# A change to a kernel

A Trainium2 kernel in Tile for eight cores. Each change is traced through the code before it is run; then its result is given, and at the end why.

## The inputs

From the reference program:

~~~python
kernel_name = 'mk_seq_preln_d1_jaxref_r8_94be7d'
_drawn_inputs = setup_float32
def setup_float32(seed: int=0):
    np.random.seed(seed)
    _w = jnp.asarray
    def _L0_attn_setup():
        import jax, jax.numpy as jnp
        import numpy as np
        D_MODEL = 128
        NUM_HEADS = 16
        DEPTH = D_MODEL // NUM_HEADS
        def _split_heads(t, B, S):
            return t.reshape(B, S, NUM_HEADS, DEPTH).transpose(0, 2, 1, 3)
        key = jax.random.key(0)
        ks = jax.random.split(key, 5)
        B, S = (2, 256)
        scale = 1.0 / np.sqrt(D_MODEL)
        return {'x': jax.random.normal(ks[0], (B, S, D_MODEL), dtype=jnp.float32), 'wq': jax.random.normal(ks[1], (D_MODEL, D_MODEL), dtype=jnp.float32) * scale, 'wk': jax.random.normal(ks[2], (D_MODEL, D_MODEL), dtype=jnp.float32) * scale, 'wv': jax.random.normal(ks[3], (D_MODEL, D_MODEL), dtype=jnp.float32) * scale, 'wo': jax.random.normal(ks[4], (D_MODEL, D_MODEL), dtype=jnp.float32) * scale, 'bo': jnp.zeros((D_MODEL,), dtype=jnp.float32)}
    _L0_attn_in = _L0_attn_setup()
    def _L0_ffn_setup():
        import jax, jax.numpy as jnp
        import numpy as np
        TOP_K = 2
        def _mlp(x, w_fc, w_proj):
            return jnp.square(jax.nn.relu(x @ w_fc.T)) @ w_proj.T
        key = jax.random.key(0)
        ks = jax.random.split(key, 6)
        B, S, D, E = (4, 256, 128, 8)
        d_ff = 4 * D
        x = jax.random.normal(ks[0], (B, S, D), dtype=jnp.float32)
        router_w = jax.random.normal(ks[1], (E, D), dtype=jnp.float32) * 0.02
        w_fc = jax.random.normal(ks[2], (E, d_ff, D), dtype=jnp.float32) * 0.02
        w_proj = jax.random.normal(ks[3], (E, D, d_ff), dtype=jnp.float32) * 0.02
        shared_fc = jax.random.normal(ks[4], (d_ff, D), dtype=jnp.float32) * 0.02
        shared_proj = jax.random.normal(ks[5], (D, d_ff), dtype=jnp.float32) * 0.02
        return {'x': x, 'router_w': router_w, 'w_fc': w_fc, 'w_proj': w_proj, 'shared_fc': shared_fc, 'shared_proj': shared_proj}
    _L0_ffn_in = _L0_ffn_setup()
    _d = {'L0_attn_x': _L0_attn_in['x'], 'L0_attn_wq': _L0_attn_in['wq'], 'L0_attn_wk': _L0_attn_in['wk'], 'L0_attn_wv': _L0_attn_in['wv'], 'L0_attn_wo': _L0_attn_in['wo'], 'L0_attn_bo': _L0_attn_in['bo'], 'L0_ffn_router_w': _L0_ffn_in['router_w'], 'L0_ffn_w_fc': _L0_ffn_in['w_fc'], 'L0_ffn_w_proj': _L0_ffn_in['w_proj'], 'L0_ffn_shared_fc': _L0_ffn_in['shared_fc'], 'L0_ffn_shared_proj': _L0_ffn_in['shared_proj']}
    _x0 = _d['L0_attn_x']
    _d['L0_attn_x'] = jax.random.normal(jax.random.fold_in(jax.random.key(0), 1), (32, 256, 128), dtype=_x0.dtype)
    del _x0
    return _d
def setup_float32(seed=0):
    import zlib
    import numpy as np
    out = dict(_drawn_inputs(seed))
    spreads = {'L0_attn_bo': (0.0, 0.1)}
    factors = {'L0_ffn_router_w': 3.234, 'L0_ffn_w_fc': 3.116, 'L0_ffn_w_proj': 2.854}
    for name, (base, spread) in spreads.items():
        noise = np.random.default_rng([zlib.crc32(name.encode()), seed]).standard_normal(out[name].shape)
        drawn = base * np.exp(spread * noise) if base else spread * noise
        out[name] = jnp.asarray(drawn.astype(out[name].dtype))
    for name, factor in factors.items():
        out[name] = (out[name] * factor).astype(out[name].dtype)
    return out
def setup_inputs():
    return {k: jnp.asarray(v).astype(jnp.bfloat16) for k, v in setup_float32(0).items()}
~~~

## The kernel

This version passes the check below. Lines that stand in the diff are not repeated here, as marked.

~~~python
from concourse import bass, mybir
from concourse.libnrt import PhysicalAddress, get_dma_mask_from_physical, logical_to_physical_core_id
from concourse.masks import make_identity
BF = mybir.dt.bfloat16
F32 = mybir.dt.float32
ACTF = mybir.ActivationFunctionType
ALU = mybir.AluOpType
AX = mybir.AxisListType
NB = 4
D = 128
E = 8
SCALE = 1.0 / (8.0 ** 0.5)
MAX_SCHATTEN = (80.0 * 8.0 ** 0.5 / 128.0) ** 8
def input_shard_spec():
    cores = ("core_a", "core_b", "hbm")
    return {
        "L0_attn_x": (cores, None, None),
        "L0_ffn_w_fc": (cores, None, None),
        "L0_ffn_w_proj": (cores, None, None),
    }
def _rank0_sends(nc, tc, cc, dst, src, sem, out):
    for arm in tc.SwitchCoreId([mybir.EngineType.Pool, mybir.EngineType.SP], n=128):
        me = arm.logical % 8
        base = arm.logical - me
        root = _phys(base)
        if me:
            cc.remote_dma(dst[:, me], src, remote_sem=sem, pid=root.pnc, routing_id=root.rid,
                          dma_engine_mask=_mask(arm.logical, base))
        else:
            total = sum(bin(_mask(base + r, base)).count("1") for r in range(1, 8))
            nc.sync.dma_start(out=out[:, 0], in_=src)
# ... lines 32 to 37 stand in the diff
    return get_dma_mask_from_physical(logical_to_physical_core_id(src), logical_to_physical_core_id(dst))
def kernel(tc, ins, outs):
    nc = tc.nc
    x, out = ins["L0_attn_x"], outs[0]
    with (
        tc.sbuf_pool(name="const", bufs=1) as cp,
        tc.sbuf_pool(name="work", bufs=2) as wp,
        tc.sbuf_pool(name="hid", bufs=4) as hp,
        tc.psum_pool(name="big", bufs=2) as pb,
        tc.psum_pool(name="acc", bufs=1) as pa,
        tc.tile_pool(name="dram", bufs=2, space=bass.MemoryType.DRAM) as dp,
    ):
        nc.scalar.preload_act_table_set("natural_log_exp_and_others")
        x_sb = cp.tile([128, NB, 2, D], BF, name="x_sb")
        wts = {}
        for n in ("wq", "wk", "wv", "wo"):
            wts[n] = cp.tile([D, D], BF, name=n)
        bo_b = cp.tile([128, D], BF, name="bo_b")
        rw = cp.tile([E, D], BF, name="rw")
        fc_nat = cp.tile([128, 2, 4, D], BF, name="fc_nat")
        pj_nat = cp.tile([128, 2, 512], BF, name="pj_nat")
        def ldw(eng, n):
            eng.dma_start(out=wts[n][:], in_=ins["L0_attn_" + n][:, :])
        nc.sync.dma_start(out=x_sb[:, 0], in_=x[0].rearrange("(p t) d -> p t d", t=2))
        ldw(nc.scalar, "wk")
        ldw(nc.sync, "wq")
        ldw(nc.scalar, "wv")
        ident = cp.tile([128, 128], BF, name="ident")
        make_identity(nc, ident[:])
        for b in range(1, NB):
            nc.sync.dma_start(out=x_sb[:, b], in_=x[b].rearrange("(p t) d -> p t d", t=2))
        nc.scalar.dma_start(out=fc_nat[:, 0], in_=ins["L0_ffn_w_fc"][0].rearrange("(p c) d -> p c d", c=4))
        nc.scalar.dma_start(out=pj_nat[:, 0], in_=ins["L0_ffn_w_proj"][0])
        nc.sync.dma_start(out=bo_b[:], in_=ins["L0_attn_bo"][None, :].to_broadcast([128, D]))
        ldw(nc.sync, "wo")
        nc.sync.dma_start(out=rw[:], in_=ins["L0_ffn_router_w"][:, :])
        nc.sync.dma_start(out=fc_nat[:, 1], in_=ins["L0_ffn_shared_fc"].rearrange("(p c) d -> p c d", c=4))
        nc.sync.dma_start(out=pj_nat[:, 1], in_=ins["L0_ffn_shared_proj"][:, :])
        eps = cp.tile([128, 1], F32, name="eps")
        nc.gpsimd.memset(eps[:], 1e-5)
        wqp = cp.tile([128, 2, 2, 128], BF, name="wqp")
        wkp = cp.tile([128, 2, 128], BF, name="wkp")
        nc.gpsimd.memset(wqp[:], 0.0)
        nc.gpsimd.memset(wkp[:], 0.0)
        wq4 = wts["wq"][:].rearrange("p (T g j d) -> p T g j d", T=2, g=4, j=2)
        wk4 = wts["wk"][:].rearrange("p (T gj d) -> p T gj d", T=2, d=8)
        wqp4 = wqp[:].rearrange("p T j (g jj d) -> p T j g jj d", g=4, jj=2)
        kbi = cp.tile([128, 1], F32, name="kbi")
        def consts():
            for j in range(2):
                nc.vector.tensor_copy(out=wqp4[:, :, j, :, j, 0:8], in_=wq4[:, :, :, j, :])
            nc.vector.tensor_copy(out=wkp[:].rearrange("p T (gj d) -> p T gj d", d=16)[:, :, :, 0:8], in_=wk4)
            nc.vector.reduce_sum(out=kbi[:], in_=ident[:].rearrange("p (a c) -> p a c", c=16)[:, :, 8], axis=AX.X)
        vm = cp.tile([128, NB, 2, 16, 9], BF, name="vm")
        nc.gpsimd.memset(vm[:, :, :, :, 8:9], 1.0)
        xb = cp.tile([128, NB, 2, D], F32, name="xb")
        rwT = cp.tile([D, E], BF, name="rwT")
        xnT = cp.tile([128, NB, 2, 128], BF, name="xnT")
        kT = cp.tile([128, 2, NB * 256], BF, name="kT")
        qT = cp.tile([128, 2, 2, NB * 256], BF, name="qT")
        wmine = cp.tile([128, 2, 1024], BF, name="wmine")
        wall = cp.tile([128, 8, 1024], BF, name="wall")
        def fcT(e, c):
            return (wmine[:, 1] if e == E else wall[:, e])[:, c * 128:(c + 1) * 128]
        def pjT(e, c):
            return (wmine[:, 1] if e == E else wall[:, e])[:, 512 + c * 128:512 + (c + 1) * 128]
        every = [cp.tile([128, 8, 2 * D], BF, name=f"every{b}") for b in range(NB)]
        def layernorm(src, dst, nt, tag, apply=nc.vector):
            st = wp.tile([128, nt, 6], F32, tag=tag + "st", name="st")
            mv = wp.tile([128, nt, 2], F32, tag=tag + "mv", name="mv")
            for t in range(nt):
                nc.vector.bn_stats(out=st[:, t], in_=src[:, t])
                nc.vector.bn_aggr(out=mv[:, t], in_=st[:, t])
            rs = wp.tile([128, nt], F32, tag=tag + "rs", name="rs")
            nc.scalar.activation(out=rs[:], in_=mv[:, :, 1], func=ACTF.Ln, bias=eps[:])
            nc.scalar.activation(out=rs[:], in_=rs[:], func=ACTF.Exp, scale=-0.5)
            for t in range(nt):
                apply.tensor_scalar(out=dst[:, t], in0=src[:, t], scalar1=mv[:, t, 0:1], scalar2=rs[:, t:t + 1],
                                        op0=ALU.subtract, op1=ALU.mult)
        xns = {}
        banks = ["m1", "m2", "yp"]
        def bank_tile(name):
            banks.append(banks.pop(0))
            return pa.tile([128, 512], F32, tag=banks[-1], name=name)
# ... lines 122 to 239 stand in the diff
            dl = wp.tile([128, 2, E], F32, tag="dl", name="dl")
# ... lines 241 to 319 stand in the diff
        nc.vector.memset(warm[:], 0.0)
        wps = pa.tile([128, 512], F32, tag="m0", name="wps")
        for _ in range(10):
            nc.tensor.matmul(wps[:], lhsT=warm[:, 0:128], rhs=warm[:], start=True, stop=True)
# ... lines 324 to 355 stand in the diff
        flags = []
        def true_max_shift(b):
            qs = wp.tile([128, 2, 2, 256], BF, tag="qs", name="qs", bufs=1)
            ks = wp.tile([128, 2, 256], BF, tag="ks", name="ks", bufs=1)
            nc.vector.tensor_copy(out=qs[:], in_=qT[:, :, :, bass.ds(b * 256, 256)])
            nc.vector.tensor_copy(out=ks[:], in_=kT[:, :, bass.ds(b * 256, 256)])
            for qt in range(2):
                qsl = slice(qt * 128, qt * 128 + 128)
                mt = wp.tile([128, 2, 2, 128], BF, tag="mt", name="mt")
                nc.vector.memset(mt[:], 0.0)
                for gp in range(2):
                    for j in range(2):
                        sc = pb.tile([128, 2, 2, 256], F32, tag="big", name="sc")
                        for gg in range(2):
                            gr = 2 * gp + gg
                            rows = slice(32 * gr, 32 * gr + 32)
                            for T in range(2):
                                nc.tensor.matmul(sc[:, gg, T], lhsT=qs[rows, T, j, qsl], rhs=ks[rows, T],
                                                 start=True, stop=True, tile_position=(32 * gr, 0))
                        mx = wp.tile([128, 2, 2], F32, tag="rmx", name="rmx")
                        nc.vector.reduce_max(out=mx[:], in_=sc[:], axis=AX.X)
                        for gg in range(2):
                            col = 32 * (2 * gp + gg) + 16 * j + 8
                            nc.vector.tensor_scalar(out=mt[:, :, j, col], in0=mx[:, gg], scalar1=-1.0, scalar2=None, op0=ALU.mult)
                tp = pb.tile([128, 4, 256], F32, tag="big", name="mtp")
                tpv = tp[:].rearrange("p a n -> p (a n)").bitcast(BF)[:, 0:512].rearrange("p (T j n) -> p T j n", T=2, j=2)
                for T in range(2):
                    for j in range(2):
                        nc.tensor.transpose(tpv[:, T, j], mt[:, T, j], ident[:])
                nc.vector.tensor_add(out=qs[:, :, :, qsl], in0=qs[:, :, :, qsl], in1=tpv)
# ... lines 386 to 401 stand in the diff
                cw.wait_inc(cw.sems[0], inc, acquire=[wall[:]])
# ... lines 403 to 472 stand in the diff
~~~

## The check

Each version is built for the chip and then run in the instruction-level simulator with its race detector on. The run must end, and the outputs must be finite and agree with the reference within bounds. A version can fail by a data race, a semaphore race, a deadlock, NaN or inf, wrong values, a read of memory that it has not written, or a refusal by the build. The simulator fills memory that was never written with NaN and refuses most reads of bytes that still belong to an earlier tile. Tile gives a tile its slot at its first write; tiles of one tag take their slots in the order in which the code first writes them, while other ready work may be reordered; a deadlock over slots is found when the kernel is built.

## Change 1, to the kernel above

~~~diff
--- before.py
+++ after.py
@@ -32,6 +32,71 @@
             cc.wait_entry_barrier(synchronizes=[dst[:]])
             cc.wait_inc(sem, total, acquire=[dst[:]])
             nc.sync.dma_start(out=out[:, 1:8], in_=dst[:, 1:8])
+class Step:
+    def __init__(self, eng, dur=0.0, cols=0, alt=0.0, after=(), sig=None, alloc=None, free=None, idle=None, lat=0.2):
+        self.eng, self.dur, self.cols, self.alt, self.after, self.sig = eng, dur, cols, alt, after, sig
+        self.alloc, self.free, self.idle, self.lat = alloc, free, idle, lat
+def _list_schedule(tasks, engines, slots, signals, warm_at):
+    live = []
+    for n, (prio, gen) in enumerate(tasks):
+        live.append([prio, n, gen, next(gen), 0.0, None])
+    held = {k: 0 for k in slots}
+    stop = set()
+    while live:
+        best = None
+        for task in live:
+            prio, n, _, st, ready, prev = task
+            if any(a not in signals for a in st.after):
+                continue
+            t = max([ready] + [signals[a] + st.lat for a in st.after])
+            if st.idle:
+                stop.add(st.idle)
+                if held.get(st.idle, 0):
+                    continue
+            elif st.alloc and st.alloc.split(":")[-1] in stop and ":" in st.alloc:
+                continue
+            if st.alloc:
+                pool = slots[st.alloc.split(":")[0]]
+                if not pool:
+                    continue
+                t = max(t, min(pool))
+            for k, opt in enumerate(st.eng.split("|")):
+                es = opt.split("+")
+                start = max([t] + [engines[e] for e in es])
+                dur = st.cols * (0.833 if start < warm_at else 0.513) / 1000 if st.cols else (st.alt if k else st.dur)
+                key = (round(start, 1), prio, k, n)
+                if k and best and best[1] is task and best[3] + best[4] <= start + dur + 0.3:
+                    continue
+                if best is None or key < best[0]:
+                    best = (key, task, es, start, dur)
+        if best is None:
+            raise RuntimeError("no step can run: " + str([(t[3].eng, t[3].after, t[3].alloc) for t in live][:6]))
+        _, task, es, start, dur = best
+        st = task[3]
+        for e in es:
+            engines[e] = start + dur
+        if st.alloc:
+            name = st.alloc.split(":")
+            slots[name[0]].remove(min(slots[name[0]]))
+            if len(name) > 1:
+                held[name[1]] = held.get(name[1], 0) + 1
+        if st.idle:
+            stop.discard(st.idle)
+        end = start + dur
+        if st.free:
+            name = st.free.split(":")
+            slots[name[0]].append(end + 0.2)
+            if len(name) > 1:
+                held[name[1]] -= 1
+        if st.sig:
+            signals[st.sig] = end
+        try:
+            nxt = task[2].send(es[0])
+            same = set(nxt.eng.split("|")[0].split("+")) & set(es)
+            task[3], task[4] = nxt, end + (0.1 if same else nxt.lat)
+        except StopIteration:
+            live.remove(task)
+    return max(engines.values())
 def _phys(logical):
     return PhysicalAddress.from_phys(logical_to_physical_core_id(logical))
 def _mask(src, dst):
@@ -122,118 +187,170 @@
         def pro_ln(b):
             xns[b] = wp.tile([128, 2, D], BF, tag="xn", name="xn", bufs=4)
             layernorm(x_sb[:, b], xns[b], 2, "l1", nc.gpsimd if b > 1 else nc.vector)
+        def pro_ln2(b):
+            yield Step("DVE", 0.6)
+            st = wp.tile([128, 2, 6], F32, tag="l1st", name="st", bufs=3)
+            mv = wp.tile([128, 2, 2], F32, tag="l1mv", name="mv", bufs=3)
+            for t in range(2):
+                nc.vector.bn_stats(out=st[:, t], in_=x_sb[:, b, t])
+            for t in range(2):
+                nc.vector.bn_aggr(out=mv[:, t], in_=st[:, t])
+            yield Step("ACT", 0.4, lat=0.4)
+            rs = wp.tile([128, 2], F32, tag="l1rs", name="rs", bufs=3)
+            nc.scalar.activation(out=rs[:], in_=mv[:, :, 1], func=ACTF.Ln, bias=eps[:])
+            nc.scalar.activation(out=rs[:], in_=rs[:], func=ACTF.Exp, scale=-0.5)
+            yield Step("Pool", 0.9, sig=f"xn{b}")
+            xns[b] = wp.tile([128, 2, D], BF, tag="xn", name="xn", bufs=4)
+            for t in range(2):
+                nc.gpsimd.tensor_scalar(out=xns[b][:, t], in0=x_sb[:, b, t], scalar1=mv[:, t, 0:1], scalar2=rs[:, t:t + 1],
+                                        op0=ALU.subtract, op1=ALU.mult)
         def pro_t(b0, n):
+            yield Step("PE", cols=256 * n, alloc="sm", after=[f"xn{b}" for b in range(b0, b0 + n)])
             pp = bank_tile("pp")
             tpv = pp[:].bitcast(BF)
             for b in range(b0, b0 + n):
                 for t in range(2):
                     c = 2 * (b - b0) + t
                     nc.tensor.transpose(tpv[:, c * 128:(c + 1) * 128], xns[b][:, t], ident[:])
+            yield Step("DVE", 0.2 * n, free="sm", sig=f"xnT{b0 + n - 1}")
             nc.vector.tensor_copy(out=xnT[:, b0:b0 + n].rearrange("p b t n -> p (b t n)"), in_=tpv[:, 0:256 * n])
-        def pro_k(b):
-            xT = xnT[:, b].rearrange("p t n -> p (t n)")
+        def xT_of(b):
+            return xnT[:, b].rearrange("p t n -> p (t n)")
+        def pro_k(b, after):
+            yield Step("PE", cols=512, alloc="sm", after=[after])
             kp = bank_tile("kp")[:].rearrange("p (T n) -> p T n", T=2)
             for T in range(2):
-                nc.tensor.matmul(kp[:, T], lhsT=wkp[:, T], rhs=xT, start=True, stop=True)
+                nc.tensor.matmul(kp[:, T], lhsT=wkp[:, T], rhs=xT_of(b), start=True, stop=True)
+            yield Step("DVE", 0.66, free="sm", sig=f"k{b}")
             nc.vector.tensor_scalar(out=kT[:, :, 256 * b:256 * b + 256], in0=kp, scalar1=kbi[:], scalar2=None, op0=ALU.add)
-        def pro_q(b, one_bank=False):
-            xT = xnT[:, b].rearrange("p t n -> p (t n)")
-            if not one_bank:
-                qp = pb.tile([128, 2, 2, 256], F32, tag="big", name="qp")
+        def pro_q(b, after):
             for T in range(2):
-                qt = bank_tile("qp1")[:].rearrange("p (j n) -> p j n", j=2) if one_bank else qp[:, T]
+                yield Step("PE", cols=512, alloc="sm", after=[after], lat=0.0)
+                qt = bank_tile("qp1")[:].rearrange("p (j n) -> p j n", j=2)
                 for j in range(2):
-                    nc.tensor.matmul(qt[:, j], lhsT=wqp[:, T, j], rhs=xT, start=True, stop=True)
-                act = nc.vector.tensor_copy if b else nc.scalar.copy
-                act(out=qT[:, T, :, 256 * b:256 * b + 256], in_=qt)
-        def pro_v(b):
-            xT = xnT[:, b].rearrange("p t n -> p (t n)")
+                    nc.tensor.matmul(qt[:, j], lhsT=wqp[:, T, j], rhs=xT_of(b), start=True, stop=True)
+                on = yield Step("ACT|DVE" if b == 0 else "DVE|ACT", 0.478 if b == 0 else 0.6, alt=0.6 if b == 0 else 0.478,
+                                free="sm", sig=f"q{b}" if T else f"q{b}a")
+                (nc.scalar.copy if on == "ACT" else nc.vector.tensor_copy)(out=qT[:, T, :, 256 * b:256 * b + 256], in_=qt)
+        def pro_v(b, after):
+            yield Step("PE", cols=256, alloc="sm", after=[after])
             vp = bank_tile("vp")
             for t in range(2):
-                nc.tensor.matmul(vp[:, t * 128:(t + 1) * 128], lhsT=xT[:, t * 128:(t + 1) * 128], rhs=wts["wv"][:], start=True, stop=True)
+                nc.tensor.matmul(vp[:, t * 128:(t + 1) * 128], lhsT=xnT[:, b, t], rhs=wts["wv"][:], start=True, stop=True)
+            yield Step("DVE", 0.33, free="sm", sig=f"v{b}")
             nc.vector.tensor_copy(out=vm[:, b, :, :, 0:8], in_=vp[:, 0:256].rearrange("p (t h d) -> p t h d", t=2, d=8))
         def weights(e):
             pv = pj_nat[:, e].rearrange("p (f c) -> p c f", c=4)
             for half in range(2):
+                yield Step("PE", cols=512, alloc="sm", lat=0.0)
                 tpv = bank_tile("tpw")[:].bitcast(BF)
                 for c in range(4):
                     nc.tensor.transpose(tpv[:, c * 128:(c + 1) * 128], pv[:, c] if half else fc_nat[:, e, c], ident[:])
+                yield Step("DVE", 0.33, free="sm", sig=f"w{e}" if half else None)
                 nc.vector.tensor_copy(out=wmine[:, e, half * 512:half * 512 + 512], in_=tpv[:, 0:512])
+            if e == 0:
+                yield Step("Pool", 0.5, sig="sent")
+                send_weights()
         def router_w():
+            yield Step("PE", cols=32, alloc="sm")
             rpv = bank_tile("rps")[:].bitcast(BF)
             nc.tensor.transpose(rpv[:, 0:E], rw[:], ident[0:E, 0:E])
+            yield Step("DVE", 0.07, free="sm", sig="rwT")
             nc.vector.tensor_copy(out=rwT[:], in_=rpv[:, 0:E])
         P_tiles = {}
         done = []
-        def att_scores(b, i):
+        scs = {}
+        def scores(b, i, gp):
             T, kt = i // 2, i % 2
-            done.append((att_scores, b, i))
+            scs[b, i, gp] = sp = pb.tile([128, 2, 2, 256], F32, tag="big", name="sp")
+            for gg in range(2):
+                g = 2 * gp + gg
+                r = slice(32 * g, 32 * g + 32)
+                nc.tensor.matmul(sp[:, gg], lhsT=kT[r, T, b * 256 + kt * 128:b * 256 + kt * 128 + 128],
+                                 rhs=qT[r, T, :, b * 256:(b + 1) * 256], start=True, stop=True, tile_position=(32 * g, 0))
+        def exps(b, i, gp):
+            T, kt = i // 2, i % 2
+            done.append((b, i, gp))
             if b not in P_tiles:
                 P_tiles[b] = wp.tile([128, 2, 16, 256], BF, tag="P", name="P", bufs=3)
-            sps = [pb.tile([128, 2, 2, 256], F32, tag="big", name="sp") for _ in range(2)]
-            for gp in range(2):
-                for gg in range(2):
-                    g = 2 * gp + gg
-                    r = slice(32 * g, 32 * g + 32)
-                    nc.tensor.matmul(sps[gp][:, gg], lhsT=kT[r, T, b * 256 + kt * 128:b * 256 + kt * 128 + 128],
-                                     rhs=qT[r, T, :, b * 256:(b + 1) * 256], start=True, stop=True, tile_position=(32 * g, 0))
-            for gp in range(2):
-                h0 = 8 * T + 4 * gp
-                nc.scalar.activation(out=P_tiles[b][:, kt, h0:h0 + 4].rearrange("p h q -> p (h q)"),
-                                     in_=sps[gp][:].rearrange("p g j q -> p (g j q)"), func=ACTF.Exp, scale=SCALE)
+            h0 = 8 * T + 4 * gp
+            nc.scalar.activation(out=P_tiles[b][:, kt, h0:h0 + 4].rearrange("p h q -> p (h q)"),
+                                 in_=scs[b, i, gp][:].rearrange("p g j q -> p (g j q)"), func=ACTF.Exp, scale=SCALE)
         x1s, ctxs, cTs, x2s, xn2s, sqs, ffn_in, hss = {}, {}, {}, {}, {}, {}, {}, {}
         chain = {}
-        def att_out(b):
-            P = P_tiles[b]
-            done.append((att_out, b))
-            if b not in chain:
-                chain[b] = pa.tile([128, 512], F32, tag=f"m{b % 3}", name="chain")
-            nd = chain[b][:, 0:288].rearrange("p (t h d) -> p t h d", t=2, d=9)
-            for h in range(16):
-                for t in range(2):
-                    for kt in range(2):
-                        nc.tensor.matmul(nd[:, t, h], lhsT=P[:, kt, h, t * 128:(t + 1) * 128], rhs=vm[:, b, kt, h],
-                                         start=(kt == 0), stop=(kt == 1))
+        def attend_half(b, i, gp):
+            yield Step("PE", 0.45, alloc="big:sc", after=[f"k{b}", f"q{b}"] + ([f"ctx{b - 3}"] if b >= 3 else []))
+            scores(b, i, gp)
+            yield Step("ACT", 0.904, free="big:sc", sig=f"P{b}.{i}.{gp}")
+            exps(b, i, gp)
+        def block(b):
+            after = [f"P{b}.{i}.{gp}" for i in range(4) for gp in range(2)] + ["safe_known", f"v{b}"]
+            if b >= 1:
+                after += ["pro_done"]
+            if b >= 3:
+                after += [f"sq{b - 3}"]
+            P = None
+            for q in range(4):
+                yield Step("PE", 0.44, after=after, lat=0.1)
+                if q == 0:
+                    chain[b] = pa.tile([128, 512], F32, tag=f"m{b % 3}", name="chain")
+                    nd = chain[b][:, 0:288].rearrange("p (t h d) -> p t h d", t=2, d=9)
+                    P = P_tiles[b]
+                for h in range(4 * q, 4 * q + 4):
+                    for t in range(2):
+                        for kt in range(2):
+                            nc.tensor.matmul(nd[:, t, h], lhsT=P[:, kt, h, t * 128:(t + 1) * 128], rhs=vm[:, b, kt, h],
+                                             start=(kt == 0), stop=(kt == 1))
+            yield Step("DVE", 0.265, sig=f"pv{b}")
             rec = wp.tile([128, 2, 16, 1], F32, tag="rec", name="rec")
             nc.vector.reciprocal(out=rec[:], in_=nd[:, :, :, 8:9])
-            if b not in ctxs:
-                ctxs[b] = wp.tile([128, 2, 16, 8], BF, tag="ctx", name="ctx")
-            ctx = ctxs[b]
+            yield Step("DVE", 0.335, sig=f"ctx{b}")
+            ctx = wp.tile([128, 2, 16, 8], BF, tag="ctx", name="ctx")
             nc.vector.tensor_mul(out=ctx[:], in0=nd[:, :, :, 0:8], in1=rec[:].to_broadcast([128, 2, 16, 8]))
-        def att_t(b):
-            ctx = ctxs[b]
+            yield Step("PE", cols=256)
             cpv = chain[b][:, 288:416].bitcast(BF)
             for t in range(2):
                 nc.tensor.transpose(cpv[:, t * 128:(t + 1) * 128], ctx[:, t].rearrange("p h d -> p (h d)"), ident[:])
+            yield Step("DVE", 0.2)
             cT = wp.tile([128, 256], BF, tag="cT", name="cT")
             nc.vector.tensor_copy(out=cT[:], in_=cpv[:, 0:256])
-            cTs[b] = cT
-        def att_wo(b):
-            cT = cTs[b]
+            yield Step("PE", cols=256)
             op = chain[b][:, 0:256]
             for t in range(2):
                 nc.tensor.matmul(op[:, t * 128:(t + 1) * 128], lhsT=cT[:, t * 128:(t + 1) * 128], rhs=wts["wo"][:], start=True, stop=True)
+            yield Step("DVE", 0.335)
             x1 = wp.tile([128, 2, D], F32, tag="x1", name="x1", bufs=4)
             nc.vector.tensor_add(out=x1[:], in0=op[:, 0:256].rearrange("p (t d) -> p t d", t=2), in1=xb[:, b])
             x1s[b] = x1
-        def ffn_ln(b):
-            x1 = x1s[b]
+            yield Step("DVE", 0.6)
+            st = wp.tile([128, 2, 6], F32, tag="l2st", name="st")
+            mv = wp.tile([128, 2, 2], F32, tag="l2mv", name="mv")
+            for t in range(2):
+                nc.vector.bn_stats(out=st[:, t], in_=x1[:, t])
+            for t in range(2):
+                nc.vector.bn_aggr(out=mv[:, t], in_=st[:, t])
+            yield Step("ACT", 0.43, lat=0.3)
+            rs = wp.tile([128, 2], F32, tag="l2rs", name="rs")
+            nc.scalar.activation(out=rs[:], in_=mv[:, :, 1], func=ACTF.Ln, bias=eps[:])
+            nc.scalar.activation(out=rs[:], in_=rs[:], func=ACTF.Exp, scale=-0.5)
+            yield Step("DVE", 0.512)
             xn = wp.tile([128, 2, D], BF, tag="xn2", name="xn2")
-            layernorm(x1, xn, 2, "l2")
-            xn2s[b] = xn
-        def ffn_t(b):
-            xn = xn2s[b]
+            for t in range(2):
+                nc.vector.tensor_scalar(out=xn[:, t], in0=x1[:, t], scalar1=mv[:, t, 0:1], scalar2=rs[:, t:t + 1],
+                                        op0=ALU.subtract, op1=ALU.mult)
+            yield Step("PE", cols=256)
             tpv = chain[b][:, 288:416].bitcast(BF)
             for t in range(2):
                 nc.tensor.transpose(tpv[:, t * 128:(t + 1) * 128], xn[:, t], ident[:])
+            yield Step("DVE", 0.2, sig=f"x2T{b}")
             x2T = wp.tile([128, 2, 128], BF, tag="x2T", name="x2T", bufs=4)
             nc.vector.tensor_copy(out=x2T[:], in_=tpv[:, 0:256].rearrange("p (t n) -> p t n", t=2))
             x2s[b] = x2T
-        def ffn_route(b):
-            x2T = x2s[b]
+            yield Step("PE", 0.06, after=["rwT"])
             lg = chain[b][:, 416:432].rearrange("p (t e) -> p t e", t=2)
             for t in range(2):
                 nc.tensor.matmul(lg[:, t], lhsT=x2T[:, t], rhs=rwT[:], start=True, stop=True)
+            yield Step("DVE", 0.38)
             m8 = wp.tile([128, 2, E], F32, tag="m8", name="m8")
             for t in range(2):
                 nc.vector.max(out=m8[:, t], in_=lg[:, t])
@@ -241,79 +358,82 @@
             nc.vector.tensor_sub(out=dl[:], in0=lg, in1=m8[:, :, 0:1].to_broadcast([128, 2, E]))
             mk = wp.tile([128, 2, E], F32, tag="mk", name="mk")
             nc.vector.tensor_tensor(out=mk[:], in0=lg, in1=m8[:, :, 1:2].to_broadcast([128, 2, E]), op=ALU.is_ge)
+            yield Step("ACT", 0.22)
             ex = wp.tile([128, 2, 2, E], F32, tag="ex", name="ex")
             nc.scalar.activation(out=ex[:, 0], in_=dl[:], func=ACTF.Exp)
             eh = wp.tile([128, 2, E], F32, tag="eh", name="eh")
             nc.scalar.activation(out=eh[:], in_=dl[:], func=ACTF.Exp, scale=0.5)
+            yield Step("DVE", 0.55)
             nc.vector.tensor_mul(out=ex[:, 1], in0=mk[:], in1=ex[:, 0])
+            mh = wp.tile([128, 2, E], F32, tag="mh", name="mh")
+            nc.vector.tensor_mul(out=mh[:], in0=eh[:], in1=mk[:])
             zs = wp.tile([128, 2, 2], F32, tag="zs", name="zs")
             nc.vector.reduce_sum(out=zs[:], in_=ex[:], axis=AX.X)
             dn = wp.tile([128, 2], F32, tag="dn", name="dn")
             nc.vector.scalar_tensor_tensor(out=dn[:], in0=zs[:, 0], scalar=1e-9, in1=zs[:, 1], op0=ALU.mult, op1=ALU.max)
+            yield Step("ACT", 0.34)
             nc.scalar.activation(out=dn[:], in_=dn[:], func=ACTF.Ln)
             nc.scalar.activation(out=dn[:], in_=dn[:], func=ACTF.Exp, scale=-0.5)
-            nc.vector.tensor_mul(out=mk[:], in0=eh[:], in1=mk[:])
+            yield Step("DVE", 0.09, sig=f"sq{b}")
             sq = wp.tile([128, 2, E], BF, tag="sq", name="sq", bufs=4)
-            nc.vector.tensor_mul(out=sq[:], in0=mk[:], in1=dn[:].unsqueeze(2).to_broadcast([128, 2, E]))
-            sqs[b] = sq
-        def ffn_bcast(b):
-            spv = chain[b][:, 432:496].bitcast(BF)
-            nc.tensor.transpose(spv[0:16, 0:128], sqs[b][:].rearrange("p t e -> p (t e)"), ident[:])
-            sqT = wp.tile([16, 128], BF, tag="sqT", name="sqT")
-            nc.vector.tensor_copy(out=sqT[:], in_=spv[0:16, 0:128])
-            sqd = dp.tile([16, 128], BF, tag="sqd", name="sqd")
-            nc.sync.dma_start(out=sqd[:], in_=sqT[:])
-            bcs[b] = wp.tile([128, 2, E, 128], BF, tag="bc", name="bc")
-            nc.sync.dma_start(out=bcs[b][:].rearrange("p t e n -> p (t e n)"),
-                              in_=sqd[:].rearrange("r n -> (r n)").unsqueeze(0).to_broadcast([128, 2048]))
-        bcs = {}
-        def ffn_scale(b):
-            sq, x2T = sqs[b], x2s[b]
-            xsT = wp.tile([128, 2, E, 128], BF, tag="xsT", name="xsT", bufs=3)
-            for t in range(2):
-                if b == 0:
+            nc.vector.tensor_mul(out=sq[:], in0=mh[:], in1=dn[:].unsqueeze(2).to_broadcast([128, 2, E]))
+            if b == 0:
+                xsT = wp.tile([128, 2, E, 128], BF, tag="xsT", name="xsT", bufs=3)
+                for t in range(2):
+                    yield Step("PE", cols=1024, alloc="big")
                     bp = pb.tile([128, E, 128], F32, tag="big", name="bp")
                     for e in range(E):
                         nc.tensor.matmul(bp[:, e], lhsT=sq[:, t, e:e + 1].to_broadcast([128, 128]), rhs=ident[:], start=True, stop=True)
+                    yield Step("DVE", 1.135, free="big", sig="xsT0" if t else None)
                     nc.vector.tensor_mul(out=xsT[:, t], in0=x2T[:, t:t + 1].to_broadcast([128, E, 128]), in1=bp[:])
-                else:
-                    nc.vector.tensor_mul(out=xsT[:, t], in0=x2T[:, t:t + 1].to_broadcast([128, E, 128]), in1=bcs[b][:, t])
+            else:
+                yield Step("PE", 0.1)
+                spv = chain[b][:, 432:496].bitcast(BF)
+                nc.tensor.transpose(spv[0:16, 0:128], sq[:].rearrange("p t e -> p (t e)"), ident[:])
+                yield Step("DVE", 0.13)
+                sqT = wp.tile([16, 128], BF, tag="sqT", name="sqT")
+                nc.vector.tensor_copy(out=sqT[:], in_=spv[0:16, 0:128])
+                yield Step("SP", 6.0)
+                sqd = dp.tile([16, 128], BF, tag="sqd", name="sqd")
+                nc.sync.dma_start(out=sqd[:], in_=sqT[:])
+                bc = wp.tile([128, 2, E, 128], BF, tag="bc", name="bc")
+                nc.sync.dma_start(out=bc[:].rearrange("p t e n -> p (t e n)"),
+                                  in_=sqd[:].rearrange("r n -> (r n)").unsqueeze(0).to_broadcast([128, 2048]))
+                yield Step("DVE", 1.21, sig=f"xsT{b}")
+                xsT = wp.tile([128, 2, E, 128], BF, tag="xsT", name="xsT", bufs=3)
+                for t in range(2):
+                    nc.vector.tensor_mul(out=xsT[:, t], in0=x2T[:, t:t + 1].to_broadcast([128, E, 128]), in1=bc[:, t])
             ffn_in[b] = xsT
-        on_dve = ((), (), (), ())
-        on_pool = ((), (), (), ())
-        def ffn_expert(b, i, e):
-            xsT = ffn_in.get(b)
+        order = [E] + list(range(E))
+        yps = {}
+        def expert(b, i):
+            e = order[i]
+            yield Step("PE", cols=1024, alloc="big", after=[f"x2T{b}", "shared"] if e == E else [f"xsT{b}", "wall"])
             hps = pb.tile([128, 4, 256], F32, tag="big", name="hps")
             for c in range(4):
-                nc.tensor.matmul(hps[:, c], lhsT=fcT(e, c), rhs=(x2s[b][:] if e == E else xsT[:, :, e]), start=True, stop=True)
+                nc.tensor.matmul(hps[:, c], lhsT=fcT(e, c), rhs=(x2s[b][:] if e == E else ffn_in[b][:, :, e]), start=True, stop=True)
+            on = yield Step("ACT|DVE", 0.904, alt=1.131, free="big")
             hr = hp.tile([128, 4, 256], BF, tag="hr", name="hr")
-            hs = hp.tile([128, 4, 256], BF, tag="hs", name="hs")
-            if i in on_dve[b]:
+            if on == "DVE":
                 nc.vector.tensor_scalar_max(out=hr[:], in0=hps[:], scalar1=0.0)
             else:
                 nc.scalar.activation(out=hr[:], in_=hps[:], func=ACTF.Relu)
-            if i in on_pool[b]:
-                nc.gpsimd.tensor_mul(out=hs[:], in0=hr[:], in1=hr[:])
-            else:
-                nc.vector.tensor_mul(out=hs[:], in0=hr[:], in1=hr[:])
-            hss[b, i] = hs
-        yps = {}
-        def ffn_y(b, i, e):
+            yield Step("DVE", 0.602, alloc="hs")
+            hs = hp.tile([128, 4, 256], BF, tag="hs", name="hs")
+            nc.vector.tensor_mul(out=hs[:], in0=hr[:], in1=hr[:])
+            yield Step("PE", cols=1024, free="hs", after=[f"Y{b}.{i - 1}" if i else f"out{b - 1}"], sig=f"Y{b}.{i}")
             if i == 0:
                 yps[b] = pa.tile([128, 2, D], F32, tag="yp", name="yp")
-            yp = yps[b]
-            hs = hss[b, i]
             for c in range(4):
                 for t in range(2):
-                    nc.tensor.matmul(yp[:, t], lhsT=hs[:, c, t * 128:(t + 1) * 128], rhs=pjT(e, c),
+                    nc.tensor.matmul(yps[b][:, t], lhsT=hs[:, c, t * 128:(t + 1) * 128], rhs=pjT(e, c),
                                      start=(i == 0 and c == 0 and t == 0), stop=(i == E and c == 3),
                                      skip_group_check=True)
         yo = cp.tile([128, NB, 2, D], BF, name="yo")
-        def ffn_out(b):
-            yp = yps[b]
-            nc.vector.tensor_add(out=yo[:, b], in0=yp[:], in1=x1s[b][:])
-        order = [E] + list(range(E))
-        def sends(b):
+        def finish(b):
+            yield Step("DVE", 0.335, after=[f"Y{b}.{E}"], sig=f"out{b}")
+            nc.vector.tensor_add(out=yo[:, b], in0=yps[b][:], in1=x1s[b][:])
+            yield Step("Pool", 0.5, lat=1.0)
             ov = out[:, :, :].rearrange("(r b) (p t) d -> b p r (t d)", r=8, t=2)
             _rank0_sends(nc, tc, cc, every[b], yo[:, b].rearrange("p t d -> p (t d)"), cc.sems[b], ov[b])
         warm = cp.tile([128, 512], BF, name="warm")
@@ -324,32 +444,41 @@
         def guard_flag():
             blk = cp.tile([128, 128], BF, name="blk")
             onecol = cp.tile([128, 16], F32, name="onecol")
+            yield Step("DVE", 0.25)
             nc.vector.reduce_sum(out=onecol[:], in_=ident[:].rearrange("p (h d) -> p h d", d=8), axis=AX.X)
             nc.vector.tensor_copy(out=blk[:].rearrange("p (h d) -> p h d", d=8), in_=onecol[:].unsqueeze(2).to_broadcast([128, 16, 8]))
+            yield Step("PE", cols=256)
             gp = pa.tile([128, 512], F32, tag="m0", name="gp")
             nc.tensor.matmul(gp[:, 0:128], lhsT=wts["wq"][:], rhs=wts["wq"][:], start=True, stop=True)
             nc.tensor.matmul(gp[:, 128:256], lhsT=wts["wk"][:], rhs=wts["wk"][:], start=True, stop=True)
+            yield Step("DVE", 0.34)
             g = cp.tile([128, 2, 128], BF, name="gram")
             nc.vector.tensor_mul(out=g[:], in0=gp[:, 0:256].rearrange("p (a n) -> p a n", a=2), in1=blk[:].unsqueeze(1).to_broadcast([128, 2, 128]))
             r = g
             for it in range(2):
+                yield Step("PE", cols=256)
                 rp = pa.tile([128, 512], F32, tag="m0", name="rp")
                 for a in range(2):
                     nc.tensor.matmul(rp[:, a * 128:(a + 1) * 128], lhsT=r[:, a if it == 0 else 1 - a], rhs=r[:, 1 - a if it == 0 else a], start=True, stop=True)
+                yield Step("DVE", 0.33)
                 r = cp.tile([128, 2, 128], BF if it == 0 else F32, name=f"prod{it}")
                 nc.vector.tensor_copy(out=r[:], in_=rp[:, 0:256].rearrange("p (a n) -> p a n", a=2))
+            yield Step("DVE", 0.2)
             pr = cp.tile([128, 128], F32, name="prsq")
             nc.vector.tensor_mul(out=pr[:], in0=r[:, 0], in1=r[:, 1])
+            yield Step("DVE", 0.35)
             rs = cp.tile([128, 1], F32, name="rowsum")
             nc.vector.reduce_sum(out=rs[:], in_=pr[:], axis=AX.X)
+            yield Step("DVE", 0.15)
             cols = cp.tile([128, 16], F32, name="cols")
             nc.vector.tensor_scalar(out=cols[:], in0=onecol[:], scalar1=rs[:], scalar2=None, op0=ALU.mult)
-            one = cp.tile([128, 1], F32, name="one")
-            nc.vector.memset(one[:], 1.0)
+            yield Step("PE", 0.15)
             hp_ = pa.tile([128, 512], F32, tag="m0", name="hsum")
             nc.tensor.matmul(hp_[0:1, 0:16], lhsT=one[:], rhs=cols[:], start=True, stop=True)
+            yield Step("DVE", 0.1)
             mx = cp.tile([1, 1], F32, name="mx")
             nc.vector.reduce_max(out=mx[:], in_=hp_[0:1, 0:16], axis=AX.X)
+            yield Step("DVE", 0.1, sig="safe")
             safe = cp.tile([1, 1], mybir.dt.int32, name="safe")
             nc.vector.tensor_scalar(out=safe[:], in0=mx[:], scalar1=MAX_SCHATTEN, scalar2=None, op0=ALU.is_lt)
             flags.append(safe)
@@ -386,16 +515,16 @@
             nc.vector.tensor_copy(out=qT[:, :, :, bass.ds(b * 256, 256)], in_=qs[:])
         def load_flag():
             flags.append(nc.values_load(flags[0][0:1, 0:1], min_val=0, max_val=1))
-        def guard(*bs):
-            redo = [a for a in done if a[1] in bs]
+        def guard():
+            yield Step("PE+ACT+DVE", 1.2, after=["safe"] + [f"q{b}" for b in range(NB)] + [f"k{b}" for b in range(NB)], idle="sc", sig="guarded")
+            flags.append(nc.values_load(flags[0][0:1, 0:1], min_val=0, max_val=1))
+            redo = list(done)
             with tc.If(flags[1] < 1):
-                if len(bs) == 1:
-                    true_max_shift(bs[0])
-                else:
-                    with tc.For_i(bs[0], bs[-1] + 1, hint_engines=()) as b:
-                        true_max_shift(b)
-                for fn, *args in redo:
-                    fn(*args)
+                with tc.For_i(0, NB, hint_engines=()) as b:
+                    true_max_shift(b)
+                for u in redo:
+                    scores(*u)
+                    exps(*u)
         def send_weights():
             with tc.collective(replica_groups=[list(range(8))], shared_outs=[wall[:]], sems=1) as cw:
                 inc = cw.remote_dma_broadcast_einops(wall[:], wmine[:, 0], remote_sem=cw.sems[0], repeat="R p f -> S p R f")
@@ -403,70 +532,52 @@
         def early(b):
             for t in range(2):
                 nc.gpsimd.tensor_add(out=xb[:, b, t], in0=x_sb[:, b, t], in1=bo_b[:])
-        with tc.manual_schedule(engines={mybir.EngineType.DVE}):
+        tasks = []
+        def add(prio, gen):
+            tasks.append((prio, gen))
+        def startup():
+            yield Step("DVE", 2.5, sig="xn0")
             pro_ln(0)
             consts()
-            pro_t(0, 1)
-            pro_k(0)
-            pro_q(0)
-            att_scores(0, 0)
-            pro_ln(1)
+            one_init()
+        def join(names, sig):
+            yield Step("SP", 0.0, after=names, sig=sig, lat=0.0)
+        one = cp.tile([128, 1], F32, name="one")
+        def one_init():
+            nc.vector.memset(one[:], 1.0)
         early(0)
-        weights(0)
-        send_weights()
-        ev = []
-        def at(when, fn, *args):
-            ev.append((when, len(ev), fn, args))
-        def expert(b, i):
-            ffn_expert(b, i, order[i])
-        def project(b, i):
-            ffn_y(b, i, order[i])
-        def keep_banks(*names):
-            banks[:] = names
-        def clear(b):
-            early(b)
+        add(0, startup())
+        add(1, pro_t(0, 1))
+        add(2, pro_k(0, "xnT0"))
+        add(3, pro_q(0, "xnT0"))
+        add(14, weights(0))
+        add(13, guard_flag())
+        for b in range(1, NB):
+            add(15 + b, pro_ln2(b))
+            add(20 + 4 * (b - 1), pro_t(b, 1))
+            add(21 + 4 * (b - 1), pro_k(b, f"xnT{b}"))
+            add(22 + 4 * (b - 1), pro_q(b, f"xnT{b}"))
+        add(31, pro_v(0, "xnT0"))
+        add(32, router_w())
+        for b in range(1, NB):
+            add(40 + 2 * b, pro_v(b, f"xnT{b}"))
+        add(41, weights(1))
+        add(0.5, guard())
+        add(0, join(["guarded"], "safe_known"))
+        add(0, join(["w1"], "shared"))
+        add(0, join(["sent"], "wall"))
+        add(0, join(["w1"] + [f"v{b}" for b in range(NB)] + [f"q{b}" for b in range(NB)], "pro_done"))
+        A_AT, C_AT = ((12, 0.1), (30, 0.9), (38, 0.9), (46, 1.2)), ((45, 1.2), (56, 1.1), (66, 1.1), (76, 1.1))
         for b in range(NB):
             for i in range(4):
-                if b or i:
-                    at((17, 25.0, 33.3, 41.2)[b] + (1.85, 1.85, 1.85, 2.4)[b] * i, att_scores, b, i)
-        at(16.91, pro_ln, 2)
-        at(16.92, pro_ln, 3)
-        at(17.1, pro_t, 1, 1)
-        at(17.15, guard_flag)
-        at(17.2, pro_k, 1)
-        at(17.3, pro_q, 1, True)
-        at(20.0, pro_t, 2, 2)
-        at(21.0, pro_k, 2)
-        at(21.1, pro_q, 2, True)
-        at(22.0, pro_k, 3)
-        at(22.5, pro_q, 3, True)
-        at(23.6, pro_v, 0)
-        at(23.7, router_w)
-        at(25.5, load_flag)
-        at(26.8, guard, 0, 1, 2, 3)
-        for b in range(1, NB):
-            at(24.3, clear, b)
-        at(30.5, pro_v, 1)
-        at(33.0, weights, 1)
-        at(36.0, pro_v, 2)
-        at(36.2, pro_v, 3)
-        for b, t in enumerate((27.1, 34.0, 42, 51.0)):
-            at(t, att_out, b)
-            at(t + 2, att_t, b)
-            at(t + 2.3, att_wo, b)
-            at(t + 2.5, ffn_ln, b)
-            at(t + 4, ffn_t, b)
-            at(t + 5, ffn_route, b)
-            if b:
-                at(t + 8, ffn_bcast, b)
-            at(t + (16 if b else 11.5), ffn_scale, b)
-        for b, (t0, dt) in enumerate(((39.5, 1.35), (51.2, 1.15), (61.6, 1.1), (71.6, 1.1))):
+                for gp in range(2):
+                    add(A_AT[b][0] + A_AT[b][1] * (2 * i + gp), attend_half(b, i, gp))
+            add(5 + b, block(b))
             for i in range(9):
-                at(t0 + dt * i, expert, b, i)
-                at(t0 + dt * i + (4.4 if i in on_pool[b] else 2.2), project, b, i)
-            at(t0 + dt * 8 + 2.3, ffn_out, b)
-            at(t0 + dt * 8 + (6 if b < NB - 1 else 2.4), sends, b)
-        ev.sort(key=lambda v: v[:2])
+                add(C_AT[b][0] + C_AT[b][1] * i, expert(b, i))
+            add(1, finish(b))
+        engines = {"PE": 13.5, "ACT": 10.5, "DVE": 10.8, "Pool": 12.0, "SP": 0.0}
+        slots = {"big": [0.0] * 2, "sm": [0.0] * 3, "hs": [0.0] * 4}
         with tc.collective(replica_groups=[list(range(8))], shared_outs=[every[b][:] for b in range(NB)], sems=NB) as cc:
-            for _, _, fn, args in ev:
-                fn(*args)
+            with tc.manual_schedule(engines={mybir.EngineType.PE, mybir.EngineType.Activation, mybir.EngineType.DVE}):
+                _list_schedule(tasks, engines, slots, {"out-1": 0.0}, 50.0)
~~~

### Trace

1. The diff, hunk by hunk.
 - Hunk 1 adds `Step` and `_list_schedule`, Python that decides the emission order. It touches no memory.
 - Hunk 2 turns prologue, attention, `block` and `expert` into generators. It touches tags `l1st/l1mv/l1rs` (bufs 3), `big`, `m1/m2/yp`, `m{b%3}`, new `mh`, the sqd/bc broadcast, and DRAM tag `sqd`.
 - Hunk 3 turns `guard_flag` into a generator and moves `one` and its memset out.
 - Hunk 4 makes `guard` one step over all four batches. `load_flag` remains but is not called.
 - Hunk 5 replaces the timed event list with `add(...)` tasks. It removes `clear` and the calls of `early(1..3)`, moves `send_weights` inside the `cc` collective, and puts PE, Activation and DVE under manual order.

2. Scheduler signals. Does every `after` name have a producer?
 - `xn0` comes from `startup`, and `xn1..3` from `pro_ln2`.
 - `xnT{b}` comes from `pro_t(b, 1)`, since b0+n-1 = b.
 - `k{b}`, `q{b}`, `v{b}`, `w0`, `w1`, `sent`, `rwT` and `safe` all come from listed tasks.
 - `guarded` gives `safe_known`, `w1` gives `shared`, and `sent` gives `wall`.
 - `out-1` is seeded by `{"out-1": 0.0}`, and `Y{b}.{i}` and `out{b}` chain onward.
 No name is orphaned.

3. Can `idle="sc"` stall the list? Once `safe` and every q and k have signalled, `stop.add("sc")` blocks new `big:sc` allocations. Held scores need only an ACT step to free themselves. Attention for b = 3 waits on `ctx0`, block 0 waits on `safe_known`, and the guard waits on neither. It closes: the held count falls to 0 and the guard runs.

4. Slots `hs`, 4 of them. Could a later expert hold the last one while an earlier one starves? Shared experts (1,0), (2,0) and (3,0) need only `x2T{b}` and `shared`, so up to three may hold `hs` while waiting for `out{b-1}`. One slot then serves batch 0. Two of its experts can be in `big` at once, and if the later one reached its square first, `Y0.{i}` would wait for ever and the list would raise. The priorities in `C_AT` (45, 56, 66, 76) favour index order. The exact tie depends on simulated times that are not formed here, so this stays possible only.

5. PSUM tag `m0`. `guard_flag` writes `gp`, `rp`, `rp` and `hsum` in turn, and `chain[0]` follows on the same tag. Is `hsum` finished? Block 0 requires `safe_known`, which follows `safe`, emitted after the `reduce_max` step, so it is. `chain[3]` reuses `m0` after `sq0`. The later reads of `chain[0]` are only `nd`, `cpv`, `op`, `tpv` and `lg`, already emitted, because b = 0 takes the `bp` path in `big`. Safe.

6. Tags `m1`, `m2` and `yp`. `bank_tile` rotates through three tags with three `sm` slots. `chain[1]` waits for `pro_done`, covering `w1`, all v and all q. `router_w` is not in that list, yet its priority 32 precedes `pro_v(1)` at 42, and nothing gates it, so it goes out before. `yps[0]` waits through `x2T0` on block 0, which starts only after the guard. By then the value projections, which need only `xnT`, have long been ready. No cycle emerges.

7. `one`. The matmul `lhsT=one[:]` reads [128, 1] F32. The only write is `nc.vector.memset(one[:], 1.0)` in `one_init()`, called from `startup`, whose step runs at 10.8 on DVE, well ahead of the `hsum` step. The generator closes over a name assigned before `_list_schedule` starts. Written in time.

8. Guard redo. `redo = list(done)` holds triples (b, i, gp), and `scores(*u)` and `exps(*u)` take that shape. `exps` appends to `done`, but the loop walks a copy. `P_tiles` has three buffers, and b = 3 starts only after `ctx0`, after the guard, so at most b = 0..2 are redone. `flags[1]` is appended just before `tc.If(flags[1] < 1)`. Consistent.

9. `mh` replaces the in-place update of `mk`: `mh = eh * mk`, then `sq = mh * dn`. `ex[:, 1]` still reads the unmodified `mk`. The arithmetic is equal.

10. Nested collective. `send_weights()` opens `tc.collective(... sems=1)` as `cw` while `cc` is open, where previously `cw` closed first. Whether the builder takes this is not shown, and the Trainium skill does not say. It is set aside.

11. Residual operand `xb`. Its read in `block(b)` is `nc.vector.tensor_add(out=x1[:], in0=op[:, 0:256]..., in1=xb[:, b])`, for b = 0, 1, 2, 3. Who writes `xb[:, 1]`?
 - The tile is `xb = cp.tile([128, NB, 2, D], F32, name="xb")`, with no initial memset.
 - The sole writer is `early(b)`: `nc.gpsimd.tensor_add(out=xb[:, b, t], in0=x_sb[:, b, t], in1=bo_b[:])`.
 - The earlier code called `early(0)` directly and `at(24.3, clear, b)` for b = 1..3, with `clear` calling `early(b)`.
 - The diff removes `def clear(b): early(b)` and that loop.

12. Could another new task supply it? `pro_ln2(b)` writes `st`, `mv`, `rs` and `xns[b]` only. `pro_t`, `pro_k`, `pro_q` and `pro_v` write `xnT`, `kT`, `qT` and `vm`. `block` writes none of it. The loops `for b in range(1, NB)` in the new tail add those generators and no `early`. The one call left is `early(0)`. The elided spans are all covered by hunks, so no unseen writer remains.

13. By hand: b = 0 reads columns written by `early(0)`. For b = 1, 2 and 3 the read covers 2·128 F32 values per partition, 1 KiB each, that no instruction writes. The pool is `const` with bufs=1. Those bytes are the simulator's NaN fill.

14. Weighing. Step 11 is certain on every schedule, provided the build gets that far. The `hs` order of step 4 and the nested collective of step 10 are only possible and would stop the build earlier. The forecast is a failure at the residual add of batch 1, a read of never-written `xb`. NaN is the nearest alternative label.

Verdict before the run: it reads memory that it has not written, or goes out of bounds (chance of passing: 3 in 100).

### Result

The version was refused by the build.

~~~text
AssertionError: In a pool, same tags must have the same bufs, align_bytes and offset, but bufs 3 != 2 or align_bytes 32 != 32 or offset None != None for l1st
~~~

## Trying a fix

Tag "l1st" is requested twice in pool "work", whose bufs is 2: `layernorm`, called by `pro_ln(0)`, takes that default, while the new `pro_ln2` asks for bufs=3. The other two pairs in the message agree. "l1mv" and "l1rs" repeat the mismatch. Only `pro_ln` still calls `layernorm`, so bufs=3 there keeps the new depth. Two further points of the change are taken up. Step 11 found that `xb` lost `early(1..3)`. And `bank_tile` rotates tags while "sm" only counts slots: the count does not say which bank was read out. A free list can hand out the bank actually read out.

~~~diff
--- before.py
+++ after.py
@@ -169,10 +169,10 @@
         every = [cp.tile([128, 8, 2 * D], BF, name=f"every{b}") for b in range(NB)]
         def layernorm(src, dst, nt, tag, apply=nc.vector):
-            st = wp.tile([128, nt, 6], F32, tag=tag + "st", name="st")
-            mv = wp.tile([128, nt, 2], F32, tag=tag + "mv", name="mv")
+            st = wp.tile([128, nt, 6], F32, tag=tag + "st", name="st", bufs=3)
+            mv = wp.tile([128, nt, 2], F32, tag=tag + "mv", name="mv", bufs=3)
             for t in range(nt):
                 nc.vector.bn_stats(out=st[:, t], in_=src[:, t])
                 nc.vector.bn_aggr(out=mv[:, t], in_=st[:, t])
-            rs = wp.tile([128, nt], F32, tag=tag + "rs", name="rs")
+            rs = wp.tile([128, nt], F32, tag=tag + "rs", name="rs", bufs=3)
             nc.scalar.activation(out=rs[:], in_=mv[:, :, 1], func=ACTF.Ln, bias=eps[:])
             nc.scalar.activation(out=rs[:], in_=rs[:], func=ACTF.Exp, scale=-0.5)
@@ -183,6 +183,5 @@
         banks = ["m1", "m2", "yp"]
         def bank_tile(name):
-            banks.append(banks.pop(0))
-            return pa.tile([128, 512], F32, tag=banks[-1], name=name)
+            return pa.tile([128, 512], F32, tag=banks.pop(0), name=name)
         def pro_ln(b):
             xns[b] = wp.tile([128, 2, D], BF, tag="xn", name="xn", bufs=4)
@@ -205,6 +204,8 @@
                 nc.gpsimd.tensor_scalar(out=xns[b][:, t], in0=x_sb[:, b, t], scalar1=mv[:, t, 0:1], scalar2=rs[:, t:t + 1],
                                         op0=ALU.subtract, op1=ALU.mult)
+            early(b)
         def pro_t(b0, n):
             yield Step("PE", cols=256 * n, alloc="sm", after=[f"xn{b}" for b in range(b0, b0 + n)])
+            bank = banks[0]
             pp = bank_tile("pp")
             tpv = pp[:].bitcast(BF)
@@ -214,4 +215,5 @@
                     nc.tensor.transpose(tpv[:, c * 128:(c + 1) * 128], xns[b][:, t], ident[:])
             yield Step("DVE", 0.2 * n, free="sm", sig=f"xnT{b0 + n - 1}")
+            banks.append(bank)
             nc.vector.tensor_copy(out=xnT[:, b0:b0 + n].rearrange("p b t n -> p (b t n)"), in_=tpv[:, 0:256 * n])
         def xT_of(b):
@@ -219,12 +221,15 @@
         def pro_k(b, after):
             yield Step("PE", cols=512, alloc="sm", after=[after])
+            bank = banks[0]
             kp = bank_tile("kp")[:].rearrange("p (T n) -> p T n", T=2)
             for T in range(2):
                 nc.tensor.matmul(kp[:, T], lhsT=wkp[:, T], rhs=xT_of(b), start=True, stop=True)
             yield Step("DVE", 0.66, free="sm", sig=f"k{b}")
+            banks.append(bank)
             nc.vector.tensor_scalar(out=kT[:, :, 256 * b:256 * b + 256], in0=kp, scalar1=kbi[:], scalar2=None, op0=ALU.add)
         def pro_q(b, after):
             for T in range(2):
                 yield Step("PE", cols=512, alloc="sm", after=[after], lat=0.0)
+                bank = banks[0]
                 qt = bank_tile("qp1")[:].rearrange("p (j n) -> p j n", j=2)
                 for j in range(2):
@@ -232,11 +237,14 @@
                 on = yield Step("ACT|DVE" if b == 0 else "DVE|ACT", 0.478 if b == 0 else 0.6, alt=0.6 if b == 0 else 0.478,
                                 free="sm", sig=f"q{b}" if T else f"q{b}a")
+                banks.append(bank)
                 (nc.scalar.copy if on == "ACT" else nc.vector.tensor_copy)(out=qT[:, T, :, 256 * b:256 * b + 256], in_=qt)
         def pro_v(b, after):
             yield Step("PE", cols=256, alloc="sm", after=[after])
+            bank = banks[0]
             vp = bank_tile("vp")
             for t in range(2):
                 nc.tensor.matmul(vp[:, t * 128:(t + 1) * 128], lhsT=xnT[:, b, t], rhs=wts["wv"][:], start=True, stop=True)
             yield Step("DVE", 0.33, free="sm", sig=f"v{b}")
+            banks.append(bank)
             nc.vector.tensor_copy(out=vm[:, b, :, :, 0:8], in_=vp[:, 0:256].rearrange("p (t h d) -> p t h d", t=2, d=8))
         def weights(e):
@@ -244,8 +252,10 @@
             for half in range(2):
                 yield Step("PE", cols=512, alloc="sm", lat=0.0)
+                bank = banks[0]
                 tpv = bank_tile("tpw")[:].bitcast(BF)
                 for c in range(4):
                     nc.tensor.transpose(tpv[:, c * 128:(c + 1) * 128], pv[:, c] if half else fc_nat[:, e, c], ident[:])
                 yield Step("DVE", 0.33, free="sm", sig=f"w{e}" if half else None)
+                banks.append(bank)
                 nc.vector.tensor_copy(out=wmine[:, e, half * 512:half * 512 + 512], in_=tpv[:, 0:512])
             if e == 0:
@@ -254,7 +264,9 @@
         def router_w():
             yield Step("PE", cols=32, alloc="sm")
+            bank = banks[0]
             rpv = bank_tile("rps")[:].bitcast(BF)
             nc.tensor.transpose(rpv[:, 0:E], rw[:], ident[0:E, 0:E])
             yield Step("DVE", 0.07, free="sm", sig="rwT")
+            banks.append(bank)
             nc.vector.tensor_copy(out=rwT[:], in_=rpv[:, 0:E])
         P_tiles = {}
~~~

Each l1 tag now has one bufs, 3, for at most 128 bytes more per partition before padding. `early(b)` follows the Pool step of every later batch, so `xb` is whole. Three "sm" slots match three list entries, each returned at its own evacuation, so the list cannot run empty. Open risks are the collective opened inside `cc`, the order of the `hs` slots, and `xsT` with three buffers for four batches. Chance of passing: 57 in 100.

The patched version was refused by the build.

~~~text
AssertionError: tc.collective cannot be nested
~~~

### A second try, on top of the first

The run shows that the first fault is gone: the tags now agree, and a second fault that it hid has come up, the one that step 10 set aside. Whether `xb` and the free list are right is still untested. `send_weights` opens `tc.collective(...)` as `cw`, but the change calls it from the generator `weights(0)`, which `_list_schedule` runs while the collective `cc` is open. The old code closed `cw` before it opened `cc`. Steps of the other tasks come on both sides of the send, so it cannot move out without breaking up the list. `cc` has the same replica group. It needs `wall` among its shared outputs and one slot more: slots 0 to 3 stay with the four batches, and slot `NB` counts the weights, with the same `acquire=[wall[:]]`.

~~~diff
--- before.py
+++ after.py
@@ -539,7 +539,6 @@
                     exps(*u)
         def send_weights():
-            with tc.collective(replica_groups=[list(range(8))], shared_outs=[wall[:]], sems=1) as cw:
-                inc = cw.remote_dma_broadcast_einops(wall[:], wmine[:, 0], remote_sem=cw.sems[0], repeat="R p f -> S p R f")
-                cw.wait_inc(cw.sems[0], inc, acquire=[wall[:]])
+            inc = cc.remote_dma_broadcast_einops(wall[:], wmine[:, 0], remote_sem=cc.sems[NB], repeat="R p f -> S p R f")
+            cc.wait_inc(cc.sems[NB], inc, acquire=[wall[:]])
         def early(b):
             for t in range(2):
@@ -591,5 +590,5 @@
         engines = {"PE": 13.5, "ACT": 10.5, "DVE": 10.8, "Pool": 12.0, "SP": 0.0}
         slots = {"big": [0.0] * 2, "sm": [0.0] * 3, "hs": [0.0] * 4}
-        with tc.collective(replica_groups=[list(range(8))], shared_outs=[every[b][:] for b in range(NB)], sems=NB) as cc:
+        with tc.collective(replica_groups=[list(range(8))], shared_outs=[every[b][:] for b in range(NB)] + [wall[:]], sems=NB + 1) as cc:
             with tc.manual_schedule(engines={mybir.EngineType.PE, mybir.EngineType.Activation, mybir.EngineType.DVE}):
                 _list_schedule(tasks, engines, slots, {"out-1": 0.0}, 50.0)
~~~

Only one collective is opened now, so the message cannot return. `cc` is bound before any generator emits its send, and each of the five slots serves one exchange. The acquire orders every expert's read of `wall` after the count. Still open are the builder's view of a broadcast and root sends in one collective, the guard's `tc.If` and loop under three manually ordered engines, and a wait cycle in the list's order over `hs`, `hr` or `xsT`. Chance of passing: 60 in 100.

The patched version passed the check.

The run confirms that the patched version builds and passes as a whole; it was not run on a chip. The patch cures both refusals and keeps the three buffers. It gives up the separate collective for the weights. "A free list must hand out the bank" is not proven: the free list was not tested alone.

## Why change 1 failed

Two rules of the build decide the case, and each comes from a message. In one pool, tiles of one tag need the same `bufs`, `align_bytes` and `offset`; here only `bufs` differs. Before the change every layer norm went through `layernorm`, so each of its tags had a single definition, with the default of the pool `work`.

The second rule is that a collective may not be opened while another is open. Before the change `send_weights()` ran on its own and left its `with` block before the block of `cc` began. As the last part of `weights(0)`, it is run by the list inside `cc`. One collective with a semaphore slot more carries the same broadcast, and the wait still acquires `wall`.

On a chip. The build refuses this version, so no program exists and nothing reaches a chip.

The trace in hindsight. Step 1 wrote down "`l1st/l1mv/l1rs` (bufs 3)" and no later step tested it. Step 12 returned to `pro_ln2` only to list what it writes. The printed `layernorm`, the pool's default and the surviving call `pro_ln(0)` show the mismatch.

Step 10 found the second refusal and set it aside, and step 14 kept it as "only possible". The run of the first try showed that it is a real fault of the change.

The missing writes of steps 11 to 13 were read correctly from the code: only `early(0)` remains while `xb[:, b]` is read for four batches. No run showed how they would have surfaced, because the build stopped first. The patched version calls `early(b)` for the other three batches too.

Step 14 called that read certain "provided the build gets that far", yet two refusals stood before it. The slot order that step 4 left possible did no harm in the patched version, which leaves the `hs` slots and the priorities as they were. Step 6 concluded "No cycle emerges" from the order in which work is emitted, but did not follow the order in which the banks are read out. The count of "sm" slots does not enforce that order, so the conclusion was not supported. Step 1 also lists five hunks where the diff has six: its hunk 2 joins the second and the third. Nothing in the forecast turns on that count.

To carry over. When a change adds a second function that makes tiles under a tag already used in the same pool, compare `bufs`, `align_bytes` and `offset` at every definition of that tag. Expand tags built by concatenation and fill in the pool's default where none is given. When a call moves into a list or generator, check which contexts are open where it now runs, above all whether it opens a collective inside another.
